# A change to a kernel

A Trainium2 kernel in raw Bass. Each change is traced through the code before it is run; then its result is given, and at the end why.

## The inputs

From the reference program:

~~~python
kernel_name = 'mk_conv_preact_d2_conv_nchw512_r4_cc65c7'
~~~

The reference program's inputs, by name, type and shape:

~~~text
x: float32 [32, 128, 16, 16]
L0_conv_grid1: float32 [128, 12]
L0_conv_base_w1: float32 [16, 128]
L0_conv_spline_w1: float32 [16, 128, 8]
L0_conv_scaler1: float32 [16, 128]
L0_conv_grid2: float32 [16, 12]
L0_conv_base_w2: float32 [128, 16]
L0_conv_spline_w2: float32 [128, 16, 8]
L0_conv_scaler2: float32 [128, 16]
L1_conv_w_pw1: float32 [256, 128]
L1_conv_w_pw2: float32 [128, 256]
L1_conv_star_scale: float32 [1]
L1_conv_star_bias: float32 [1]
L1_conv_rw_fc1_w: float32 [64, 128, 1, 1]
L1_conv_rw_fc1_b: float32 [64]
L1_conv_rw_conv_w: float32 [64, 64, 1, 1]
L1_conv_rw_conv_b: float32 [64]
L1_conv_rw_fc2_w: float32 [1024, 64, 1, 1]
L1_conv_rw_fc2_b: float32 [1024]
L1_conv_sp_fc1_w: float32 [64, 128, 3, 3]
L1_conv_sp_fc1_b: float32 [64]
L1_conv_sp_fc2_w: float32 [1024, 64, 3, 3]
L1_conv_sp_fc2_b: float32 [1024]
L1_conv_complex_weights: float32 [16, 9, 4, 2]
L1_conv_spatial_weights: float32 [16, 16, 4]
~~~

## The kernel

This version passes the check below. Parts that the changes do not touch are left out, as marked.

~~~python
from contextlib import ExitStack
import numpy as np
import concourse.bass as bass
from concourse import mybir
F32 = mybir.dt.float32
F16 = mybir.dt.float16
BF16 = mybir.dt.bfloat16
I32 = mybir.dt.int32
ALU = mybir.AluOpType
ACT = mybir.ActivationFunctionType
AX = mybir.AxisListType.X
P = 128
NB = 32
C = 128
SIDE = 16
HW = SIDE * SIDE
MED = 2 * C
NF = 4
HID = 64
TAPS = 9
PAD = SIDE + 2
KH = 16
KNOTS = 12
ORDER = 3
NK = KNOTS - 1 - ORDER
GROUP = 4
EPS = 1e-5
FMAX = 3.4028235e38
IT = 4
NIT = NB // IT
PAIRS = 5
GROUPS = 6
LEFT_PART = [0, 0, 0, 1, 1, 2]
RIGHT_PART = [0, 1, 2, 0, 1, 0]
X_CHUNKS = 8
HALF = NB // 2
def pair_tap(p):
    return min(2 * p, TAPS - 2)
def slots():
    inner = range(1, SIDE // 2)
    half = SIDE // 2
    found = [((0, 0), (0, half)), ((half, 0), (half, half))]
    for first in (0, 1):
        for ky in range(first, SIDE, 2):
            found += [((ky, kx), (ky, kx)) for kx in inner]
        for ky in range(first, half, 2):
            if ky:
                found += [((ky, kx), (ky, kx)) for kx in (0, half)]
    assert len(found) == P
    return found
# ... lines 51 to 78 left out
class Steps:
    def __init__(self, eng, sem):
        self.eng, self.sem, self.base, self.n = eng, sem, 0, 0
    def did(self, ins):
        ins.then_inc(self.sem, 1)
        self.n += 1
    def settle(self):
        self.eng.wait_ge(self.sem, self.base + self.n)
    def then(self, ins):
        self.did(ins)
        self.settle()
    def enter(self, start, i, per):
        self.base, self.n = start + i * per, 0
    def leave(self, start, rounds, per):
        assert self.n == per, self.n
        self.base, self.n = start + rounds * per, 0
EARLY = {"ident": P, "group": P, "grid1": KNOTS, "spline1": NK * KH, "base1": KH, "scaler1": KH}
KAN2 = {"grid2": KNOTS, "spline2": NK * C, "base2": C, "scaler2": C}
LATER = {"conv": TAPS * HID, "rw1": HID, "pw1": MED, "rwc": P, "pw2": MED, "logit_bias": 16, "hidden_bias": 3,
         "star": 2, "forward": 4 * 64, "inverse": 2 * P, "pixel_filters": 2 * NF}
SYM = {"sym": 4 * 2 * P, "filters": 2 * 2 * NF}
def columns(pack, name):
    lo = sum(list(pack.values())[:list(pack).index(name)])
    return slice(lo, lo + pack[name])
def build(nc, x, early, kan2, later, sym, branch_r, branch_s, out):
    ctx = ExitStack()
    with ctx:
        def sb(name, shape, dt=F32):
            return ctx.enter_context(nc.sbuf_tensor(name, shape, dt))
        def ps(name, shape, dt=F32):
            return ctx.enter_context(nc.psum_tensor(name, shape, dt))
        def sem(name):
            return ctx.enter_context(nc.semaphore(name))
        x_all = sb("x_all", [P, NB, HW])
# ... lines 113 to 117 left out
        def of(tensor, pack, name):
            return tensor[:, columns(pack, name)]
# ... lines 120 to 146 left out
        ident_b = sb("ident_b", [P, P], BF16)
        coef = sb("coef", [P, 4, NB])
        eps = sb("eps", [P, 1])
        filters = sb("filters", [P, 512], BF16)
# ... lines 151 to 167 left out
        k_rhs = sb("k_rhs", [P, NK + 1, NB])
        zpads = sb("zpads", [P, 2, 2, IT, PAD, PAD], F16)
        zpad = [zpads[:, u] for u in range(2)]
        z32 = sb("z32", [P, IT, HW])
        r1 = sb("r1", [P, 512])
        s1 = sb("s1", [P, 2, SIDE, SIDE])
        r2 = sb("r2", [P, 2, HW], BF16)
        r2_pair = sb("r2_pair", [P, 2])
        r2_sum = sb("r2_sum", [P, NIT, 2])
        rows = sb("rows", [P, 3, 2, SIDE])
        win = sb("win", [P, 3, 3, NIT, 2])
        win_p = sb("win_p", [P, PAIRS, NB])
        r2_p = sb("r2_p", [HID, NB])
# ... lines 181 to 199 left out
        mixed_pixel = bank[3].rearrange("p (m s) -> p m s", m=2)
        in_x = [sem(f"in_x{n}") for n in range(X_CHUNKS)]
        in_early, in_kan2, in_later, in_sym, in_branch = (sem(n) for n in (
            "in_early", "in_kan2", "in_later", "in_sym", "in_branch"))
        zeroed, const_set, kan_w_ready, inv_ready = (sem(n) for n in ("zeroed", "const_set", "kan_w_ready", "inv_ready"))
        dve_step, pool_step = sem("dve_step"), sem("pool_step")
        max_cols, max_rows, max_diag, max_done, max_ready = (sem(n) for n in (
            "max_cols", "max_rows", "max_diag", "max_done", "max_ready"))
        scaled, split_hi, split_lo = sem("scaled"), sem("split_hi"), sem("split_lo")
        filt_done, filt_copied, filt_cols, filt_ready = (sem(n) for n in ("filt_done", "filt_copied", "filt_cols", "filt_ready"))
        dist_ready, rel_ready, gm_in, gm_out, var_ready, std_ready, kan_in, kan_sig, kan_rhs, kan_done, coef_ready = (
            [sem(f"{name}{half}") for half in range(2)] for name in (
                "dist_ready", "rel_ready", "gm_in", "gm_out", "var_ready", "std_ready", "kan_in", "kan_sig",
                "kan_rhs", "kan_done", "coef_ready"))
        tables_set = sem("tables_set")
        zh_ready, zl_ready, z_kept = sem("zh_ready"), sem("zl_ready"), sem("z_kept")
        rw1_done, conv_done, rwc_done = sem("rw1_done"), sem("conv_done"), sem("rwc_done")
        r1_ready, s1_ready, r2_ready = sem("r1_ready"), sem("s1_ready"), sem("r2_ready")
        r2_kept, win_ready = sem("r2_kept"), sem("win_ready")
        sums_ready, logits_done, copied, turned, soft_in, soft_exp = (sem(n) for n in (
            "sums_ready", "logits_done", "copied", "turned", "soft_in", "soft_exp"))
        rt_ready, rt_dup, rt_done, rt_out = sem("rt_ready"), sem("rt_dup"), sem("rt_done"), sem("rt_out")
        v_done, relu_ready, sq_ready, xp_ready, eo_ready = (sem(n) for n in (
            "v_done", "relu_ready", "sq_ready", "xp_ready", "eo_ready"))
        dft_done, xt_done, w_done, spec_ready, sw_ready = (sem(n) for n in (
            "dft_done", "xt_done", "w_done", "spec_ready", "sw_ready"))
        terms_ready, prod_ready, qt_ready, y_done, y_ready = (sem(n) for n in (
            "terms_ready", "prod_ready", "qt_ready", "y_done", "y_ready"))
        sp_done, sp_added, folded_done, folded_ready, waves_ready, fin_ready, stored = (sem(n) for n in (
            "sp_done", "sp_added", "folded_done", "folded_ready", "waves_ready", "fin_ready", "stored"))
        def one(ap, n):
            if isinstance(n, int):
                return ap[:, n]
            return ap[:, bass.ds(n, 1)].squeeze(1)
        def half_of(half):
            return slice(half * HALF, (half + 1) * HALF)
        kan_bank = [bank[6], bank[7]]
        gm_var, gm_mean, kan_hid, kan_out = ([b[:, n * HALF:(n + 1) * HALF] for b in kan_bank] for n in (0, 2, 4, 6))
        block = ctx.enter_context(nc.Block())
        @block.sync
        def _(sp):
            k = NB // X_CHUNKS
            def load(n):
                sp.dma_start(x_all[:, n * k:(n + 1) * k, :],
                             x[n * k:(n + 1) * k].rearrange("b c h w -> c b (h w)")).then_inc(in_x[n], 16)
            sp.dma_start(early_sb[:, :], early).then_inc(in_early, 16)
# ... lines 246 to 252 left out
            out_v = out.rearrange("b c h w -> c b (h w)")
            with sp.Fori(0, NB) as i:
                sp.wait_ge(fin_ready, i + 1)
                sp.dma_start(one(out_v, i), one(x_all, i)).then_inc(stored, 16)
            sp.wait_ge(stored, 16 * NB)
        @block.gpsimd
        def _(pool):
# ... lines 260 to 266 left out
            pool.tensor_tensor(kan2_t[:, 0:NK, :], kan2_t[:, 0:NK, :],
                               scaler2_sb.unsqueeze(1).broadcast_to([KH, NK, C]), ALU.mult).then_inc(kan_w_ready, 1)
            pool.wait_ge(filt_copied, 1)
            pool.wait_ge(in_later, 16)
# ... lines 271 to 276 left out
            for g in range(GROUPS):
                for branch in range(2):
                    sides = slice(2 * branch, 2 * branch + 2)
                    col = g * 8 + (1 - branch) * NF
                    pool.tensor_copy(f_cols[:, sides, col:col + NF], f_part[:, RIGHT_PART[g], sides, :]).then_inc(filt_cols, 1)
            def places(half, layer):
                n = (C, KH)[layer]
                images = half_of(half)
                pool.wait_ge(inv_ready, 2)
                pool.wait_ge(dist_ready[half], layer + 1)
                for k in range(1, ORDER + 1):
                    m = KNOTS - k
                    pool.tensor_tensor(k_rel[0:n, k - 1, 0:m, images], k_dist[0:n, 0:m, images],
                                       k_inv[0:n, layer, k - 1, 0:m].unsqueeze(2).broadcast_to([n, m, HALF]), ALU.mult).then_inc(rel_ready[half], 1)
            places(0, 0)
            pool.wait_ge(split_hi, 1)
            pool.tensor_tensor(split_l[:, :], split_src, split_h[:, :], ALU.subtract).then_inc(split_lo, 1)
            places(0, 1)
            places(1, 0)
            places(1, 1)
            pool.memset(rt_cols[:, :, :, :], 0.0).then_inc(zeroed, 1)
            def products(i):
                pool.wait_ge(terms_ready, 3 * i + 3)
                if not isinstance(i, int) or i >= 1:
                    pool.wait_ge(y_done, i)
                halved = [t[:, :, :, :].rearrange("p m a (o s) -> p m a o s", o=2) for t in (t_re, t_im)]
                pool.tensor_tensor(prod[:, :, :, 0, :], halved[0][:, :, 0], halved[1][:, :, 1], ALU.subtract).then_inc(prod_ready, 1)
                pool.tensor_tensor(prod[:, :, :, 1, :], halved[0][:, :, 1], halved[1][:, :, 0], ALU.add).then_inc(prod_ready, 1)
            def unfold(i):
                pool.wait_ge(folded_ready, i + 1)
                if not isinstance(i, int) or i >= 1:
                    pool.wait_ge(fin_ready, i)
                pool.tensor_tensor(waves[:, 0, :], folded[:, 0, :], folded[:, 1, :], ALU.add).then_inc(waves_ready, 1)
                pool.tensor_tensor(waves[:, 1, :], folded[:, 0, :], folded[:, 1, :], ALU.subtract).then_inc(waves_ready, 1)
                pool.wait_ge(waves_ready, 2 * i + 2)
                pool.wait_ge(sp_added, i + 1)
                pool.tensor_tensor(one(x_all, i), one(x_all, i), waves[:, :, :].rearrange("p u s -> p (u s)"), ALU.add).then_inc(fin_ready, 1)
            products(0)
            products(1)
            unfold(0)
            with pool.Fori(2, NB) as i:
                products(i)
                unfold(i - 1)
            unfold(NB - 1)
        @block.scalar
        def _(act):
# ... lines 323 to 328 left out
            act.activation(f_res[:, 0:2, :], bank[5][:, 0:2 * NF].rearrange("p (a f) -> p a f", a=2), ACT.Identity).then_inc(filt_copied, 1)
            def deviation(half, n):
                act.wait_ge(const_set, 1)
                act.wait_ge(var_ready[half], n)
                act.activation(small[:, 0, half_of(half)], gm_var[half], ACT.Sqrt, bias=eps[:, 0:1]).then_inc(std_ready[half], 1)
            def sigmoid_sum(half, layer):
                n, sums = ((KH, kan_hid), (C, kan_out))[layer]
                act.wait_ge(kan_done[half], layer + 1)
                act.activation(k_in[0:n, 1, half_of(half)], sums[half][0:n, :], ACT.Sigmoid).then_inc(kan_sig[half], 1)
            def sigmoid_in(half, layer):
                n = (C, KH)[layer]
                act.wait_ge(kan_in[half], layer + 1)
                act.activation(k_in[0:n, 1, half_of(half)], k_in[0:n, 0, half_of(half)], ACT.Sigmoid).then_inc(kan_sig[half], 1)
            deviation(0, 1)
            sigmoid_in(0, 0)
            act.wait_ge(max_ready, 1)
            for n, span in enumerate(spans):
                act.activation(later_sb[:, span], later_sb[:, span], ACT.Identity, scale=w_inv[:, n:n + 1]).then_inc(scaled, 1)
            act.wait_ge(scaled, 3)
            act.activation(split_h[:, :], split_src, ACT.Identity).then_inc(split_hi, 1)
            sigmoid_sum(0, 0)
            sigmoid_in(0, 1)
            act.wait_ge(filt_done, 2)
            act.activation(filters[:, :], bank[4].bitcast(BF16)[:, 0:512], ACT.Identity).then_inc(filt_ready, 1)
            sigmoid_sum(0, 1)
            deviation(0, 2)
            def z_high(it, u):
                if not isinstance(it, int) or it >= 2:
                    act.wait_ge(conv_done, it - 1)
                    act.wait_ge(rw1_done, it - 1)
                    act.wait_ge(z_kept, 2 * it - 2)
                for k in range(IT):
                    b = it * IT + k
                    act.activation(zpad[u][:, 0, k, 1:SIDE + 1, 1:SIDE + 1],
                                   one(x_all, b).rearrange("p (h w) -> p h w", w=SIDE), ACT.Identity,
                                   bias=one(coef[:, 3, :].unsqueeze(2), b),
                                   scale=one(coef[:, 2, :].unsqueeze(2), b)).then_inc(zh_ready, 1)
            def hidden(it, u):
                act.wait_ge(rw1_done, it + 1)
                if not isinstance(it, int) or it >= 1:
                    act.wait_ge(rwc_done, it)
                act.activation(r1[:, :], bank[2 + u], ACT.Relu, bias=bias_col[:, 1:2], scale=w_max[:, 1:2]).then_inc(r1_ready, 1)
                act.wait_ge(conv_done, it + 1)
                if not isinstance(it, int) or it >= 1:
                    act.wait_ge(win_ready, it)
                    act.wait_ge(r2_kept, it)
                act.activation(s1[:, :, :, :].rearrange("p j h w -> p (j h w)"), bank[u], ACT.Relu,
                               bias=bias_col[:, 0:1], scale=w_max[:, 0:1]).then_inc(s1_ready, 1)
                act.wait_ge(rwc_done, it + 1)
                if not isinstance(it, int) or it >= 1:
                    act.wait_ge(r2_ready, 2 * it)
                for j in range(2):
                    act.activation(r2[:, j, :], bank[5 + u][:, j * HW:(j + 1) * HW], ACT.Relu,
                                   bias=bias_col[:, 2:3], accum_out=r2_pair[:, j:j + 1]).then_inc(r2_ready, 1)
            act.wait_ge(zeroed, 2)
            act.wait_ge(coef_ready[0], 1)
            z_high(0, 0)
            z_high(1, 1)
            deviation(1, 1)
            sigmoid_in(1, 0)
            hidden(0, 0)
            sigmoid_sum(1, 0)
            sigmoid_in(1, 1)
            z_high(2, 0)
            sigmoid_sum(1, 1)
            deviation(1, 2)
            act.wait_ge(coef_ready[1], 1)
            with act.Fori(1, 3) as j:
                hidden(2 * j - 1, 1)
                z_high(2 * j + 1, 1)
                hidden(2 * j, 0)
                z_high(2 * j + 2, 0)
            def logits_copy(half):
                act.wait_ge(logits_done, half + 1)
                if half:
                    act.wait_ge(turned, 1)
                act.activation(by_image[:, :, :].rearrange("p s m -> p (s m)"), bank[7 - half], ACT.Identity).then_inc(copied, 1)
            def exponentials(half):
                act.wait_ge(soft_in, half + 1)
                act.activation(logit, logit, ACT.Exp).then_inc(soft_exp, 1)
            def repeated_parts(half):
                for g in range(GROUPS):
                    part = LEFT_PART[g]
                    if g != LEFT_PART.index(part):
                        act.wait_ge(rt_ready, 3 * half + part + 1)
                        act.activation(rt_cols[:, half * HALF:(half + 1) * HALF, :, g * 8:g * 8 + 8].rearrange("p b m c -> p c m b"),
                                       rt_part[part][:, :, :].rearrange("p (c m) b -> p c m b", m=2), ACT.Identity).then_inc(rt_dup, 1)
            def relu_square(i):
                act.wait_ge(v_done, i + 1)
                if not isinstance(i, int) or i >= 1:
                    act.wait_ge(sq_ready, i)
                act.activation(relu_v[:, :], bank[0], ACT.Relu, scale=w_max[:, 2:3]).then_inc(relu_ready, 1)
                act.wait_ge(relu_ready, i + 1)
                if not isinstance(i, int) or i >= 1:
                    act.wait_ge(xp_ready, i)
                act.activation(sq_v[:, :], relu_v[:, :], ACT.Square).then_inc(sq_ready, 1)
            def spectrum(i):
                act.wait_ge(dft_done, i + 1)
                if not isinstance(i, int) or i >= 1:
                    act.wait_ge(terms_ready, 3 * i)
                act.activation(spec[:, :, :, :].rearrange("p m a s -> p (m a s)"), bank[2], ACT.Identity).then_inc(spec_ready, 1)
            def spatial_mix(i):
                act.wait_ge(w_done, i + 1)
                if not isinstance(i, int) or i >= 1:
                    act.wait_ge(qt_ready, i)
                act.activation(swt[:, :, :], mixed_pixel, ACT.Identity).then_inc(sw_ready, 1)
            def route_copy(i):
                act.wait_ge(rt_done, i + 1)
                if not isinstance(i, int) or i >= 1:
                    act.wait_ge(w_done, i)
                act.activation(route[:, :, :], bank[7][:, 0:2 * P].rearrange("p (m c) -> p m c", m=2), ACT.Identity).then_inc(rt_out, 1)
            def y_copy(i):
                act.wait_ge(y_done, i + 1)
                if not isinstance(i, int) or i >= 1:
                    act.wait_ge(folded_done, i)
                act.activation(y_sb[:, :, :].rearrange("p a d -> p (a d)"), bank[1][:, 0:2 * C], ACT.Identity).then_inc(y_ready, 1)
            def folded_copy(i):
                act.wait_ge(folded_done, i + 1)
                if not isinstance(i, int) or i >= 1:
                    act.wait_ge(waves_ready, 2 * i)
                act.activation(folded[:, :, :].rearrange("p u s -> p (u s)"), bank[7][:, 2 * P:], ACT.Identity).then_inc(folded_ready, 1)
            hidden(5, 1)
            logits_copy(0)
            z_high(7, 1)
            hidden(6, 0)
            exponentials(0)
# ... lines 455 to 470 left out
            def round_of(i):
                relu_square(i + 2)
                spectrum(i + 1)
                spatial_mix(i + 1)
                route_copy(i + 2)
                y_copy(i)
                folded_copy(i)
            repeated_parts(1)
            with act.Fori(1, NB - 2) as i:
                round_of(i)
            spectrum(NB - 1)
# ... lines 482 to 487 left out
        def _(dve):
# ... lines 489 to 493 left out
            tt(kan1_t[:, 0:NK, :], kan1_t[:, 0:NK, :],
               scaler1_sb.unsqueeze(1).broadcast_to([C, NK, KH]), ALU.mult).then_inc(kan_w_ready, 1)
            dve.tensor_copy(ident_b[:, :], ident).then_inc(const_set, 1)
            def inverses(layer, n, grid):
                for k in range(1, ORDER + 1):
                    steps.did(tt(k_den[0:n, layer, k - 1, 0:KNOTS - k], grid[:, k:KNOTS], grid[:, 0:KNOTS - k], ALU.subtract))
                steps.settle()
                for k in range(1, ORDER + 1):
                    last = dve.reciprocal(k_inv[0:n, layer, k - 1, 0:KNOTS - k], k_den[0:n, layer, k - 1, 0:KNOTS - k])
                    if k < ORDER:
                        steps.did(last)
                last.then_inc(inv_ready, 1)
# ... lines 506 to 508 left out
            def statistics(n):
                dve.wait_ge(in_x[n], 16)
                for b in range(n * NB // X_CHUNKS, (n + 1) * NB // X_CHUNKS):
                    steps.did(dve.bn_stats(stats[:, b, :], x_all[:, b, :]))
            t0, t1, t2, t3, t4, t5 = (small[:, n, :] for n in range(1, 7))
            def channel_stats(half):
                images = half_of(half)
                m_e, m_o, v_e, v_o = (stats[:, images, n] for n in (1, 4, 2, 5))
                steps.settle()
                steps.did(tt(t0[:, images], m_e, m_o, ALU.add))
                steps.did(tt(t1[:, images], m_e, m_o, ALU.subtract))
                steps.did(tt(t2[:, images], v_e, v_o, ALU.add))
                steps.settle()
                dve.tensor_scalar(mean[:, images], t0[:, images], 0.5, None, ALU.mult).then_inc(gm_in[half], 1)
                steps.then(dve.scalar_tensor_tensor(out=t3[:, images], in0=t1[:, images], scalar=0.25, in1=t1[:, images],
                                                    op0=ALU.mult, op1=ALU.mult))
                steps.did(dve.scalar_tensor_tensor(out=var[:, images], in0=t2[:, images], scalar=1.0 / HW, in1=t3[:, images],
                                                   op0=ALU.mult, op1=ALU.add))
                dve.wait_ge(gm_in[half], 1)
            def group_spread(half, n):
                images = half_of(half)
                dve.wait_ge(gm_out[half], n)
                steps.did(dve.tensor_copy(g_mean[:, images], gm_mean[half]))
                steps.then(tt(t0[:, images], mean[:, images], gm_mean[half], ALU.subtract))
                steps.then(tt(t4[:, images], t0[:, images], t0[:, images], ALU.mult))
                tt(t5[:, images], t4[:, images], var[:, images], ALU.add).then_inc(gm_in[half], 1)
            def inverse_deviation(half, n):
                images = half_of(half)
                dve.wait_ge(std_ready[half], n)
                steps.then(dve.reciprocal(small[:, 7, images], small[:, 0, images]))
            def kan_input(half):
                images = half_of(half)
                inverse_deviation(half, 1)
                steps.then(tt(t1[:, images], t0[:, images], small[:, 7, images], ALU.mult))
                steps.did(tt(nan_mask[:, images], t1[:, images], t1[:, images], ALU.is_equal))
                steps.then(dve.memset(t2[:, images], 0.0))
                steps.then(dve.copy_predicated(t2[:, images], nan_mask[:, images], t1[:, images]))
                dve.tensor_scalar(k_in[:, 0, images], t2[:, images], FMAX, -FMAX, ALU.min, ALU.max).then_inc(kan_in[half], 1)
                dve.wait_ge(kan_in[half], 1)
            def kan_layer(half, layer):
                n, grid = ((C, grid1_sb), (KH, grid2_sb))[layer]
                images = half_of(half)
                s = k_in[0:n, 0, images].unsqueeze(1)
                full = [n, KNOTS, HALF]
                tt(k_dist[0:n, :, images], s.broadcast_to(full), grid.unsqueeze(2).broadcast_to(full), ALU.subtract).then_inc(dist_ready[half], 1)
                dve.wait_ge(dist_ready[half], layer + 1)
                steps.then(dve.tensor_scalar(k_ge[0:n, :, images], k_dist[0:n, :, images], 0.0, None, ALU.is_ge))
                steps.then(dve.scalar_tensor_tensor(out=k_bas[0:n, :, images], in0=k_dist[0:n, 1:KNOTS, images], scalar=0.0,
                                                    in1=k_ge[0:n, 0:KNOTS - 1, images], op0=ALU.is_lt, op1=ALU.mult))
                for k in range(1, ORDER + 1):
                    m = KNOTS - k
                    dve.wait_ge(rel_ready[half], ORDER * layer + k)
                    steps.then(tt(k_t[0:n, 0:m, images], k_rel[0:n, k - 1, 0:m, images], k_bas[0:n, 0:m, images], ALU.mult))
                    steps.then(tt(k_u[0:n, 0:m - 1, images], k_t[0:n, 0:m - 1, images], k_t[0:n, 1:m, images], ALU.subtract))
                    if k < ORDER:
                        steps.then(tt(k_bas[0:n, 0:m - 1, images], k_u[0:n, 0:m - 1, images], k_bas[0:n, 1:m, images], ALU.add))
                    else:
                        tt(k_rhs[0:n, 0:NK, images], k_u[0:n, 0:NK, images], k_bas[0:n, 1:m, images], ALU.add).then_inc(kan_rhs[half], 1)
                dve.wait_ge(kan_sig[half], 1 + 2 * layer)
                tt(k_rhs[0:n, NK, images], k_in[0:n, 0, images], k_in[0:n, 1, images], ALU.mult).then_inc(kan_rhs[half], 1)
            def kan_hidden(half):
                images = half_of(half)
                dve.wait_ge(kan_sig[half], 2)
                tt(k_in[0:KH, 0, images], kan_hid[half][0:KH, :], k_in[0:KH, 1, images], ALU.mult).then_inc(kan_in[half], 1)
                dve.wait_ge(kan_in[half], 2)
            def image_coefficients(half):
                ca, cb = (coef[:, n, half_of(half)] for n in range(2))
                images = half_of(half)
                dve.wait_ge(kan_sig[half], 4)
                steps.then(tt(t1[:, images], k_in[:, 1, images], small[:, 7, images], ALU.mult))
                steps.did(dve.tensor_scalar(ca, t1[:, images], 1.0, None, ALU.add))
                steps.then(dve.scalar_tensor_tensor(out=cb, in0=g_mean[:, images], scalar=-1.0, in1=t1[:, images], op0=ALU.mult, op1=ALU.mult))
                steps.did(tt(t2[:, images], ca, mean[:, images], ALU.mult))
                steps.then(tt(t3[:, images], ca, ca, ALU.mult))
                steps.did(tt(var[:, images], t3[:, images], var[:, images], ALU.mult))
                tt(mean[:, images], t2[:, images], cb, ALU.add).then_inc(gm_in[half], 1)
                dve.wait_ge(gm_in[half], 3)
                steps.settle()
            def z_coefficients(half):
                images = half_of(half)
                ca, cb, cza, czb = (coef[:, n, images] for n in range(4))
                inverse_deviation(half, 2)
                steps.did(tt(cza, ca, small[:, 7, images], ALU.mult))
                steps.then(tt(t1[:, images], cb, g_mean[:, images], ALU.subtract))
                tt(czb, t1[:, images], small[:, 7, images], ALU.mult).then_inc(coef_ready[half], 1)
                dve.wait_ge(coef_ready[half], 1)
            for n in range(X_CHUNKS // 2):
# ... lines 596 to 598 left out
            dve.wait_ge(in_later, 16)
            for n, span in enumerate(spans):
                dve.tensor_reduce(maxima[:, n:n + 1], later_sb[:, span], AX, ALU.max, apply_absolute_value=True).then_inc(max_cols, 1)
            kan_input(0)
# ... lines 603 to 605 left out
            dve.tensor_scalar(maxima_d[:, :], ident[0:3, 0:3], maxima_t[:, 0:1], None, ALU.mult).then_inc(max_diag, 1)
            statistics(4)
            dve.wait_ge(max_done, 1)
            steps.then(dve.tensor_scalar(w_max[:, :], bank[0][:, 256:259], 1e-30, None, ALU.max))
            dve.reciprocal(w_inv[:, :], w_max[:, :]).then_inc(max_ready, 1)
            kan_hidden(0)
            kan_layer(0, 1)
            statistics(5)
            image_coefficients(0)
            statistics(6)
            group_spread(0, 2)
            statistics(7)
            channel_stats(1)
            z_coefficients(0)
            group_spread(1, 1)
            ca, cb, cza, czb = (coef[:, n, :] for n in range(4))
            def z_low(it, u):
                base = it * IT
                for k in range(IT):
                    steps.did(dve.tensor_scalar(z32[:, k, :], one(x_all, base + k), one(cza.unsqueeze(2), base + k),
                                                one(czb.unsqueeze(2), base + k), ALU.mult, ALU.add))
                steps.settle()
                dve.wait_ge(zh_ready, base + IT)
                inner = zpad[u][:, :, :, 1:SIDE + 1, 1:SIDE + 1]
                z4 = z32[:, :, :].rearrange("p k (h w) -> p k h w", w=SIDE)
                tt(inner[:, 1], z4, inner[:, 0], ALU.subtract).then_inc(zl_ready, 1)
                for k in range(IT):
                    steps.did(dve.tensor_scalar(one(x_all, base + k), one(x_all, base + k), one(ca.unsqueeze(2), base + k),
                                                one(cb.unsqueeze(2), base + k), ALU.mult, ALU.add))
                steps.settle()
                dve.wait_ge(zl_ready, it + 1)
                kept = z_all[:, bass.ds(base, IT), :, :] if not isinstance(base, int) else z_all[:, base:base + IT, :, :]
                for part in range(2):
                    dve.tensor_copy(kept[:, :, part, :].rearrange("p k (h w) -> p k h w", w=SIDE),
                                    inner[:, part]).then_inc(z_kept, 1)
            def windows(it):
                dve.wait_ge(s1_ready, it + 1)
                flat = s1[:, :, :, :].rearrange("p j h w -> p (j h) w")
                mid = rows[:, 1, :, :].rearrange("p j h -> p (j h)")
                steps.then(dve.tensor_reduce(mid, flat, AX, ALU.add))
                steps.did(tt(rows[:, 0, :, :], rows[:, 1, :, :], s1[:, :, :, SIDE - 1], ALU.subtract))
                steps.then(tt(rows[:, 2, :, :], rows[:, 1, :, :], s1[:, :, :, 0], ALU.subtract))
                def at(ky):
                    w = win[:, ky]
                    return w[:, :, it, :] if isinstance(it, int) else w[:, :, bass.ds(it, 1), :].squeeze(2)
                steps.then(dve.tensor_reduce(at(1), rows[:, :, :, :], AX, ALU.add))
                steps.did(tt(at(0), at(1), rows[:, :, :, SIDE - 1], ALU.subtract))
                tt(at(2), at(1), rows[:, :, :, 0], ALU.subtract).then_inc(win_ready, 1)
                dve.wait_ge(win_ready, it + 1)
                steps.settle()
                dve.wait_ge(r2_ready, 2 * it + 2)
                dve.tensor_copy(one(r2_sum, it), r2_pair[:, :]).then_inc(r2_kept, 1)
            z_low(0, 0)
            z_low(1, 1)
            kan_input(1)
            kan_layer(1, 0)
            windows(0)
            kan_hidden(1)
            kan_layer(1, 1)
            z_low(2, 0)
            image_coefficients(1)
            group_spread(1, 2)
            z_coefficients(1)
            start = steps.base + steps.n
            per = 2 * (2 * IT + 5)
            with dve.Fori(1, 3) as j:
                steps.enter(start - per, j, per)
                windows(2 * j - 1)
                z_low(2 * j + 1, 1)
                windows(2 * j)
                z_low(2 * j + 2, 0)
            steps.leave(start, 2, per)
            def image_sums(half):
                dve.wait_ge(zeroed, 4)
                if half:
                    dve.wait_ge(logits_done, 1)
                its = slice(half * NIT // 2, (half + 1) * NIT // 2)
                dve.wait_ge(r2_kept, its.stop)
                win_b = win_p[:, :, :].rearrange("p q (n g j) -> p q n g j", g=2, j=2)[:, :, its]
                taps = win[:, :, :, :, :].rearrange("p a b n j -> p (a b) n j")[:, :, its]
                r2_b = r2_p[:, :].rearrange("p (n g j) -> p n g j", g=2, j=2)[:, its]
                for g in range(2):
                    rows_g = slice(HID * g, HID * g + HID)
                    for u in range(2):
                        rows_u = slice(HID * u, HID * u + HID)
                        dve.tensor_scalar(win_b[rows_u, 0:4, :, g, :], taps[rows_g, u:8:2], 1.0 / HW, None, ALU.mult).then_inc(sums_ready, 1)
                    dve.tensor_scalar(win_b[HID:P, 4, :, g, :], taps[rows_g, 8], 1.0 / HW, None, ALU.mult).then_inc(sums_ready, 1)
                    dve.tensor_scalar(r2_b[:, :, g, :], r2_sum[rows_g, its, :], 1.0 / HW, None, ALU.mult).then_inc(sums_ready, 1)
            by_filter = logit.rearrange("p (s f m) b -> p s f (m b)", s=2, f=NF)
            over = [P, 2, NF, 2 * HALF]
            sm = rt_max[:, 0:2, :]
            def logits(half):
                dve.wait_ge(turned, half + 1)
                steps.then(tt(logit, bank[7 - half][:, 0:16 * HALF].rearrange("p (t b) -> p t b", b=HALF),
                              bias_t.unsqueeze(2).broadcast_to([P, 16, HALF]), ALU.add))
                steps.then(dve.tensor_reduce(sm, by_filter.rearrange("p s f q -> p s q f"), AX, ALU.max))
                tt(by_filter, by_filter, sm.unsqueeze(2).broadcast_to(over), ALU.subtract).then_inc(soft_in, 1)
            def routing(half):
                dve.wait_ge(soft_exp, half + 1)
                steps.then(dve.tensor_reduce(sm, by_filter.rearrange("p s f q -> p s q f"), AX, ALU.add))
                steps.then(dve.reciprocal(rt_max[:, 2:4, :], sm))
                steps.then(tt(by_filter, by_filter, rt_max[:, 2:4, :].unsqueeze(2).broadcast_to(over), ALU.mult))
                dve.wait_ge(zeroed, 6)
                if half:
                    dve.wait_ge(rt_dup, 3)
                src = logit
                for part in range(3):
                    g = LEFT_PART.index(part)
                    own = rt_cols[:, half * HALF:(half + 1) * HALF, :, g * 8:g * 8 + 8].rearrange("p b m c -> p c m b")
                    if part < 2:
                        dve.tensor_copy(rt_part[part][:, :, :], src).then_inc(rt_ready, 1)
                        dve.wait_ge(rt_ready, 3 * half + part + 1)
                        steps.did(dve.tensor_copy(own, rt_part[part][:, :, :].rearrange("p (c m) b -> p c m b", m=2)))
                        steps.then(tt(rt_res, src, rt_part[part][:, :, :], ALU.subtract))
                        src = rt_res
                    else:
                        dve.tensor_copy(own, src.rearrange("p (c m) b -> p c m b", m=2)).then_inc(rt_ready, 1)
            def halves(i):
                dve.wait_ge(sq_ready, i + 1)
                if not isinstance(i, int) or i >= 1:
                    dve.wait_ge(xt_done, i)
                dve.tensor_scalar(xp.rearrange("p t m -> p (t m)"), sq_v, star[:, 0:1],
                                  star[:, 1:2], ALU.mult, ALU.add).then_inc(xp_ready, 1)
                dve.wait_ge(xp_ready, i + 1)
                if not isinstance(i, int) or i >= 1:
                    dve.wait_ge(dft_done, i)
                    dve.wait_ge(eo_ready, i)
                steps.did(tt(eo[:, 0, :], xp[:, 0, :], xp[:, 1, :], ALU.add))
                steps.settle()
                tt(eo[:, 1, :], xp[:, 0, :], xp[:, 1, :], ALU.subtract).then_inc(eo_ready, 1)
            def terms(i):
                dve.wait_ge(spec_ready, i + 1)
                dve.wait_ge(w_done, i + 1)
                if not isinstance(i, int) or i >= 1:
                    dve.wait_ge(prod_ready, 2 * i)
                wide_shape = [P, 2, 2, P - 2]
                tt(t_re[:, :, :, 2:P], spec[:, :, :, 2:P], mixed_slot[:, :, 0, 2:P].unsqueeze(2).broadcast_to(wide_shape), ALU.mult).then_inc(terms_ready, 1)
                tt(t_im[:, :, :, 2:P], spec[:, :, :, 2:P], mixed_slot[:, :, 1, 2:P].unsqueeze(2).broadcast_to(wide_shape), ALU.mult).then_inc(terms_ready, 1)
                tt(t_re[:, :, :, 0:2], spec[:, :, :, 0:2], mixed_slot[:, :, :, 0:2], ALU.mult).then_inc(terms_ready, 1)
            def spatial(i):
                dve.wait_ge(sw_ready, i + 1)
                dve.wait_ge(xt_done, i + 1)
                if not isinstance(i, int) or i >= 1:
                    dve.wait_ge(sp_done, i)
                tt(qt[:, :, :], bank[5].rearrange("p (m s) -> p m s", m=2), swt[:, :, :], ALU.mult).then_inc(qt_ready, 1)
            def finish(i):
                dve.wait_ge(sp_done, i + 1)
                tt(one(x_all, i), bank[6][:, 0:HW], one(x_all, i), ALU.add).then_inc(sp_added, 1)
            image_sums(0)
            windows(5)
            z_low(7, 1)
            logits(0)
            windows(6)
            routing(0)
            halves(0)
            windows(7)
            image_sums(1)
            terms(0)
            halves(1)
            spatial(0)
            terms(1)
            logits(1)
            halves(2)
            spatial(1)
            finish(0)
            routing(1)
            def round_of(i):
                terms(i + 1)
                halves(i + 2)
                spatial(i + 1)
                finish(i)
            start = steps.base + steps.n
            with dve.Fori(1, NB - 2) as i:
                steps.enter(start - 1, i, 1)
                round_of(i)
            steps.leave(start, NB - 3, 1)
            terms(NB - 1)
            spatial(NB - 1)
            finish(NB - 2)
            finish(NB - 1)
        @block.tensor
        def _(pe):
            mm = pe.matmul
            def turn(dst, src, n):
                return pe.transpose(dst, src, ident[0:n, 0:n])
# ... lines 791 to 797 left out
            def group_means(half, n):
                pe.wait_ge(gm_in[half], 2 * n - 1)
                mm(gm_mean[half], group, mean[:, half_of(half)], start=True, stop=True).then_inc(gm_out[half], 1)
            def group_variances(half, n):
                pe.wait_ge(gm_in[half], 2 * n)
                mm(gm_var[half], group, small[:, 6, half_of(half)], start=True, stop=True).then_inc(var_ready[half], 1)
            def kan_sums(half, layer):
                n, w, dst, outputs = ((C, kan1_t, kan_hid[half], KH), (KH, kan2_t, kan_out[half], C))[layer]
                pe.wait_ge(kan_w_ready, 2)
                for k in range(NK + 1):
                    if k in (0, NK):
                        pe.wait_ge(kan_rhs[half], 2 * layer + 1 + k // NK)
                    for o in range(0, outputs, 32):
                        outs = slice(o, min(o + 32, outputs))
                        last = mm(dst[outs, :], w[:, k, outs], k_rhs[0:n, k, half_of(half)], start=(k == 0), stop=(k == NK))
                last.then_inc(kan_done[half], 1)
            pe.wait_ge(in_early, 16)
            group_means(0, 1)
            pe.wait_ge(max_cols, 3)
            turn(bank[0][0:3, 128:256], maxima[:, :], P).then_inc(max_rows, 1)
            group_variances(0, 1)
            kan_sums(0, 0)
            pe.wait_ge(max_diag, 1)
            pe.wait_ge(const_set, 3)
            mm(bank[0][:, 256:259], ones[:, :], maxima_d[:, :], start=True, stop=True).then_inc(max_done, 1)
            pe.wait_ge(filt_cols, 2 * GROUPS)
            for n in range(4):
                last = pe.transpose(bank[4].bitcast(BF16)[:, n * P:(n + 1) * P], f_cols[:, n, :], ident_b[:, :])
            last.then_inc(filt_done, 1)
            kan_sums(0, 1)
            group_means(0, 2)
            group_variances(0, 2)
            group_means(1, 1)
            group_variances(1, 1)
            pe.wait_ge(split_lo, 1)
            passes = ((conv_h, 0), (conv_l, 0), (conv_h, 1))
            def pointwise(it, u):
                pe.wait_ge(zl_ready, it + 1)
                if not isinstance(it, int) or it >= 2:
                    pe.wait_ge(r1_ready, it - 1)
                    pe.wait_ge(s1_ready, it - 1)
                    pe.wait_ge(r2_ready, 2 * it - 2)
                for n, (w, part) in enumerate(passes):
                    for g in range(2):
                        last = mm(bank[2 + u][HID * g:HID * g + HID, :], w[:, TAPS, :],
                                  zpad[u][:, part, 2 * g:2 * g + 2, 1:SIDE + 1, 1:SIDE + 1], start=(n == 0), stop=(n == 2))
                last.then_inc(rw1_done, 1)
            def taps(u, n):
                w, part = passes[n]
                for t in range(TAPS):
                    dy, dx = divmod(t, 3)
                    for g in range(2):
                        last = mm(bank[u][HID * g:HID * g + HID, :], w[:, t, :],
                                  zpad[u][:, part, 2 * g:2 * g + 2, dy:dy + SIDE, dx:dx + SIDE],
                                  start=(n == 0 and t == 0), stop=(n == 2 and t == TAPS - 1))
                if n == 2:
                    last.then_inc(conv_done, 1)
            def second_pointwise(it, u):
                pe.wait_ge(r1_ready, it + 1)
                mm(bank[5 + u], rwc_t, r1[:, :], start=True, stop=True).then_inc(rwc_done, 1)
            def branches(it, u):
                pointwise(it, u)
                for n in range(3):
                    taps(u, n)
                second_pointwise(it, u)
            pointwise(0, 0)
            taps(0, 0)
            taps(0, 1)
            kan_sums(1, 0)
            taps(0, 2)
            second_pointwise(0, 0)
            pointwise(1, 1)
            taps(1, 0)
            kan_sums(1, 1)
            taps(1, 1)
            group_means(1, 2)
            taps(1, 2)
            group_variances(1, 2)
            second_pointwise(1, 1)
            with pe.Fori(1, 3) as j:
                branches(2 * j, 0)
                branches(2 * j + 1, 1)
            def logits(half):
                pe.wait_ge(in_branch, 32)
                pe.wait_ge(sums_ready, 8 * (half + 1))
                for p in range(PAIRS):
                    for f in range(NF):
                        mm(bank[7 - half][NB * f:NB * f + NB, 0:MED], win_p[:, p, :], sp_t[:, p, f, :],
                           start=(p == 0), stop=(p == PAIRS - 1))
                for f in range(NF):
                    last = mm(bank[7 - half][NB * f:NB * f + NB, MED:2 * MED], r2_p[:, :], rwf_t[:, f, :], start=True, stop=True)
                last.then_inc(logits_done, 1)
            def turn_logits(half):
                pe.wait_ge(copied, half + 1)
                dst = bank[7 - half][:, 0:16 * HALF].rearrange("p (s f m b) -> p s m f b", s=2, f=NF, m=2)
                pick = ident.rearrange("p (f b) -> p f b", f=NF)[:, :, half * HALF:(half + 1) * HALF]
                for s in range(2):
                    for m in range(2):
                        last = mm(dst[:, s, m], by_image[:, s, m * P:(m + 1) * P], pick, start=True, stop=True)
                last.then_inc(turned, 1)
            logits(0)
            branches(6, 0)
            def expand(i):
                if not isinstance(i, int) or i >= 1:
                    pe.wait_ge(relu_ready, i)
                z = one(z_all, i)
                for t in range(2):
                    cols = slice(t * P, (t + 1) * P)
                    for n, (part, w) in enumerate(((0, pw1_h), (1, pw1_h), (0, pw1_l))):
                        last = mm(bank[0][:, t * MED:(t + 1) * MED], z[:, part, cols], w, start=(n == 0), stop=(n == 2))
                last.then_inc(v_done, 1)
            def transform(i):
# ... lines 910 to 920 left out
                for m in range(2):
                    for t in range(2):
                        last = turn(bank[5][:, m * HW + t * P:m * HW + (t + 1) * P], xp[:, t, m * P:(m + 1) * P], P)
                last.then_inc(xt_done, 1)
            def mix(i):
                pe.wait_ge(rt_out, i + 1)
                if not isinstance(i, int) or i >= 1:
                    pe.wait_ge(terms_ready, 3 * i)
                    pe.wait_ge(sw_ready, i)
                for m in range(2):
                    for side in range(2):
                        last = mm(bank[4 - side][:, m * HW:(m + 1) * HW], route[:, m, :], filters[:, side * HW:(side + 1) * HW],
                                  start=True, stop=True)
                last.then_inc(w_done, 1)
            def turn_route(i):
                if isinstance(i, int) and i == 0:
                    pe.wait_ge(rt_ready, 3)
                    pe.wait_ge(rt_dup, 3)
                if not isinstance(i, int) or i >= 1:
                    pe.wait_ge(rt_out, i)
                if not isinstance(i, int) or i >= 3:
                    pe.wait_ge(folded_ready, i - 2)
                cols = one(rt_cols, i)
                for m in range(2):
                    last = mm(bank[7][:, m * P:(m + 1) * P], cols[:, m, :], ident_b[:, :], start=True, stop=True)
                last.then_inc(rt_done, 1)
            def reduce(i):
                pe.wait_ge(prod_ready, 2 * i + 2)
                if not isinstance(i, int) or i >= 1:
                    pe.wait_ge(y_ready, i)
                for odd in range(2):
                    for m in range(2):
                        last = mm(bank[1][:, odd * C:(odd + 1) * C], prod[:, m, odd].rearrange("p a s -> p (a s)"), pw2_t[:, m, :],
                                  start=(m == 0), stop=(m == 1))
                last.then_inc(y_done, 1)
            def compose(i, turned_routes):
# ... lines 957 to 959 left out
                for m in range(2):
                    last = mm(bank[6][:, 0:HW], pw2_t[:, m, :], qt[:, m, :], start=(m == 0), stop=(m == 1))
                last.then_inc(sp_done, 1)
                pe.wait_ge(y_ready, i + 1)
# ... lines 964 to 970 left out
            pe.wait_ge(z_kept, 2)
            pe.wait_ge(s1_ready, NIT - 1)
            expand(0)
            branches(NIT - 1, 1)
            pe.wait_ge(r2_ready, 2 * NIT - 2)
            transform(0)
            pe.wait_ge(soft_in, 1)
# ... lines 978 to 987 left out
            turn_route(2)
            pe.wait_ge(s1_ready, NIT)
            reduce(0)
            pe.wait_ge(soft_in, 2)
            compose(0, 3)
            def round_of(i):
                expand(i + 2)
                transform(i + 1)
                mix(i + 1)
                turn_route(i + 2)
                reduce(i)
                compose(i, i + 3)
# ... lines 1000 to 1011 left out
def packed(pack, rows, parts):
    assert list(parts) == list(pack)
    flat = [np.reshape(parts[name], (rows, pack[name])) for name in pack]
    return np.ascontiguousarray(np.concatenate(flat, axis=1))
# ... lines 1016 to 1046 left out
def kernel(**inputs):
    import concourse.bacc as bacc
    from concourse.bass_utils import run_bass_kernel_spmd
    nc = bacc.Bacc("TRN2", target_bir_lowering=False, num_devices=1)
    arrays, args = {}, []
    for name, a in layout(inputs).items():
        arrays[f"in_{name}"] = a = np.ascontiguousarray(a)
        args.append(nc.dram_tensor(f"in_{name}", a.shape, mybir.dt.from_np(a.dtype), kind="ExternalInput").ap())
    args.append(nc.dram_tensor("out_0", (NB, C, SIDE, SIDE), F32, kind="ExternalOutput").ap())
    build(nc, *args)
    r = run_bass_kernel_spmd(nc, [arrays], core_ids=[0])
    return r.results[0]["out_0"]
~~~

## The check

Each version is built for the chip and then run in the instruction-level simulator with its race detector on. The run must end, and the outputs must be finite and agree with the reference within bounds. A version can fail by a data race, a semaphore race, a deadlock, NaN or inf, wrong values, a read of memory that it has not written, or a refusal by the build. The simulator fills memory that was never written with NaN and refuses most reads of bytes that still belong to an earlier tile.

## Change 1, to the kernel above

~~~diff
--- before.py
+++ after.py
@@ -212,6 +212,7 @@
                 "dist_ready", "rel_ready", "gm_in", "gm_out", "var_ready", "std_ready", "kan_in", "kan_sig",
                 "kan_rhs", "kan_done", "coef_ready"))
         tables_set = sem("tables_set")
+        x1_ready = sem("x1_ready")
         zh_ready, zl_ready, z_kept = sem("zh_ready"), sem("zl_ready"), sem("z_kept")
         rw1_done, conv_done, rwc_done = sem("rw1_done"), sem("conv_done"), sem("rwc_done")
         r1_ready, s1_ready, r2_ready = sem("r1_ready"), sem("s1_ready"), sem("r2_ready")
@@ -289,12 +290,23 @@
                     pool.tensor_tensor(k_rel[0:n, k - 1, 0:m, images], k_dist[0:n, 0:m, images],
                                        k_inv[0:n, layer, k - 1, 0:m].unsqueeze(2).broadcast_to([n, m, HALF]), ALU.mult).then_inc(rel_ready[half], 1)
             places(0, 0)
+            places(0, 1)
             pool.wait_ge(split_hi, 1)
             pool.tensor_tensor(split_l[:, :], split_src, split_h[:, :], ALU.subtract).then_inc(split_lo, 1)
-            places(0, 1)
             places(1, 0)
+            def residual(it):
+                pool.wait_ge(zl_ready, it + 1)
+                images = slice(it * IT, it * IT + IT) if isinstance(it, int) else bass.ds(it * IT, IT)
+                for n, op in enumerate((ALU.mult, ALU.add)):
+                    pool.tensor_tensor(x_all[:, images, :], x_all[:, images, :],
+                                       coef[:, n, images].unsqueeze(2).broadcast_to([P, IT, HW]), op).then_inc(x1_ready, 1)
+                    if n == 0:
+                        pool.wait_ge(x1_ready, 2 * it + 1)
+            residual(0)
             places(1, 1)
             pool.memset(rt_cols[:, :, :, :], 0.0).then_inc(zeroed, 1)
+            with pool.Fori(1, NIT) as it:
+                residual(it)
             def products(i):
                 pool.wait_ge(terms_ready, 3 * i + 3)
                 if not isinstance(i, int) or i >= 1:
@@ -341,13 +353,13 @@
                 act.activation(k_in[0:n, 1, half_of(half)], k_in[0:n, 0, half_of(half)], ACT.Sigmoid).then_inc(kan_sig[half], 1)
             deviation(0, 1)
             sigmoid_in(0, 0)
+            sigmoid_sum(0, 0)
+            sigmoid_in(0, 1)
             act.wait_ge(max_ready, 1)
             for n, span in enumerate(spans):
                 act.activation(later_sb[:, span], later_sb[:, span], ACT.Identity, scale=w_inv[:, n:n + 1]).then_inc(scaled, 1)
             act.wait_ge(scaled, 3)
             act.activation(split_h[:, :], split_src, ACT.Identity).then_inc(split_hi, 1)
-            sigmoid_sum(0, 0)
-            sigmoid_in(0, 1)
             act.wait_ge(filt_done, 2)
             act.activation(filters[:, :], bank[4].bitcast(BF16)[:, 0:512], ACT.Identity).then_inc(filt_ready, 1)
             sigmoid_sum(0, 1)
@@ -383,9 +395,9 @@
             act.wait_ge(zeroed, 2)
             act.wait_ge(coef_ready[0], 1)
             z_high(0, 0)
-            z_high(1, 1)
             deviation(1, 1)
             sigmoid_in(1, 0)
+            z_high(1, 1)
             hidden(0, 0)
             sigmoid_sum(1, 0)
             sigmoid_in(1, 1)
@@ -618,7 +630,7 @@
             channel_stats(1)
             z_coefficients(0)
             group_spread(1, 1)
-            ca, cb, cza, czb = (coef[:, n, :] for n in range(4))
+            cza, czb = coef[:, 2, :], coef[:, 3, :]
             def z_low(it, u):
                 base = it * IT
                 for k in range(IT):
@@ -629,10 +641,6 @@
                 inner = zpad[u][:, :, :, 1:SIDE + 1, 1:SIDE + 1]
                 z4 = z32[:, :, :].rearrange("p k (h w) -> p k h w", w=SIDE)
                 tt(inner[:, 1], z4, inner[:, 0], ALU.subtract).then_inc(zl_ready, 1)
-                for k in range(IT):
-                    steps.did(dve.tensor_scalar(one(x_all, base + k), one(x_all, base + k), one(ca.unsqueeze(2), base + k),
-                                                one(cb.unsqueeze(2), base + k), ALU.mult, ALU.add))
-                steps.settle()
                 dve.wait_ge(zl_ready, it + 1)
                 kept = z_all[:, bass.ds(base, IT), :, :] if not isinstance(base, int) else z_all[:, base:base + IT, :, :]
                 for part in range(2):
@@ -656,18 +664,18 @@
                 dve.wait_ge(r2_ready, 2 * it + 2)
                 dve.tensor_copy(one(r2_sum, it), r2_pair[:, :]).then_inc(r2_kept, 1)
             z_low(0, 0)
-            z_low(1, 1)
             kan_input(1)
             kan_layer(1, 0)
-            windows(0)
+            z_low(1, 1)
             kan_hidden(1)
             kan_layer(1, 1)
+            windows(0)
             z_low(2, 0)
             image_coefficients(1)
             group_spread(1, 2)
             z_coefficients(1)
             start = steps.base + steps.n
-            per = 2 * (2 * IT + 5)
+            per = 2 * (IT + 5)
             with dve.Fori(1, 3) as j:
                 steps.enter(start - per, j, per)
                 windows(2 * j - 1)
@@ -767,6 +775,7 @@
             logits(1)
             halves(2)
             spatial(1)
+            dve.wait_ge(x1_ready, 2 * NIT)
             finish(0)
             routing(1)
             def round_of(i):
@@ -813,9 +822,9 @@
                 last.then_inc(kan_done[half], 1)
             pe.wait_ge(in_early, 16)
             group_means(0, 1)
+            group_variances(0, 1)
             pe.wait_ge(max_cols, 3)
             turn(bank[0][0:3, 128:256], maxima[:, :], P).then_inc(max_rows, 1)
-            group_variances(0, 1)
             kan_sums(0, 0)
             pe.wait_ge(max_diag, 1)
             pe.wait_ge(const_set, 3)
@@ -860,18 +869,14 @@
                 for n in range(3):
                     taps(u, n)
                 second_pointwise(it, u)
-            pointwise(0, 0)
-            taps(0, 0)
-            taps(0, 1)
+            branches(0, 0)
             kan_sums(1, 0)
-            taps(0, 2)
-            second_pointwise(0, 0)
             pointwise(1, 1)
             taps(1, 0)
+            taps(1, 1)
             kan_sums(1, 1)
-            taps(1, 1)
+            taps(1, 2)
             group_means(1, 2)
-            taps(1, 2)
             group_variances(1, 2)
             second_pointwise(1, 1)
             with pe.Fori(1, 3) as j:
~~~

### Trace

1. Hunks in order.
- A semaphore `x1_ready` is added.
- Pool: `places(0, 1)` moves ahead of the `split_hi` wait. `residual(it)` is new and reads and writes `x_all` and reads `coef` rows 0 and 1. `residual(0)` sits before `places(1, 1)`, and trips 1..7 follow the `rt_cols` memset.
- ACT: `sigmoid_sum(0, 0)` and `sigmoid_in(0, 1)` move ahead of the `max_ready` wait. `z_high(1, 1)` moves behind `sigmoid_in(1, 0)`.
- DVE: `z_low` loses its in-place `x_all` update. `z_low(1, 1)` and `windows(0)` move later. `per` becomes `2 * (IT + 5)`. A wait `x1_ready >= 2 * NIT` precedes `finish(0)`.
- PE: `group_variances(0, 1)` moves ahead of the `max_cols` wait. `branches(0, 0)` is whole before `kan_sums(1, 0)`. `taps(1, 1)` precedes `kan_sums(1, 1)`, and `taps(1, 2)` precedes `group_means(1, 2)`.

2. Can Pool overwrite `x_all` while an older reader is busy? `residual(0)` waits `zl_ready >= 1`. That increment is on `tt(inner[:, 1], z4, inner[:, 0], ...)`, which DVE issues after `steps.settle()` (its four `z32` reads of images 0..3 complete) and after `dve.wait_ge(zh_ready, base + IT)` (the four ACT reads complete). The statistics were settled in `channel_stats(1)`. For it=4, `zl_ready >= 5` implies `zh_ready >= 20` and images 16..19 read by both. For it=7 the wait is 8, images 28..31. ACT's later `z_high` reads other images. The wait on `zl_ready` closes it.

3. Are `coef` rows 0 and 1 complete when Pool reads them? Half 0 is written in `image_coefficients(0)`, which ends in `steps.settle()` well before `z_low(0, 0)`. Half 1 is first needed at it=4; `z_low(4, 0)` lies in the DVE loop at j=2, behind `image_coefficients(1)` and its settle. Trips 1..3 read columns 4..15 while DVE may write 16..31, so the bytes are disjoint.

4. Within `residual`, the add reads what the multiply wrote. `pool.wait_ge(x1_ready, 2 * it + 1)` supplies the wait between the two. Could another increment meet that wait? Before it=1's wait only three increments have been issued, and 3 is required, so every one must have landed. At it=7 it is 15 of 15. The total is 16, which equals `2 * NIT`.

5. Who reads the new `x_all` next? `finish(i)` reads and writes it on DVE, always after the wait for 16. `unfold` on Pool touches it after `sp_added >= i + 1`, behind `finish(i)`. The stores wait on `fin_ready`. The spectral branch reads `z_all`, not `x_all`. All printed consumers are behind the wait.

6. Operands: Pool sees SBUF fp32 only, in shape [128, 4, 256], with a broadcast second input; `coef[:, n, images]` is [128, 4] before `unsqueeze(2)`. The dynamic `bass.ds(it * IT, IT)` has the form used for `kept`. No PSUM operand enters Pool. Multiply then add in fp32 matches the removed `tensor_scalar` arithmetic.

7. Step counting: `windows` makes mid, rows 0, rows 2, at(1), at(0), which is 5. `z_low` now makes 4. Two of each give 18 = `2 * (4 + 5)`. At j=1 the base is `start - 18 + 18 = start`; after two rounds `leave` sets `start + 36`. The removed block's settle guarded only the removed writes; `z32` is settled earlier, and the `zl_ready` wait before the copies remains. The names `ca, cb` dropped at outer level are rebound locally where used.

8. Early-phase cycle? ACT now blocks in `sigmoid_sum(0, 0)` on `kan_done[0] >= 1`, then in `sigmoid_in(0, 1)` on `kan_in[0] >= 2`. PE gives the first after `group_variances(0, 1)` (gm_in 2), the `max_cols` turn, and `kan_rhs`. DVE reaches `kan_hidden(0)` after `max_done`, which PE issues after `kan_sums(0, 0)`, `max_diag` and `const_set`. None needs ACT's scaling. `kan_hidden(0)` gets `kan_sig[0] = 2` and raises `kan_in[0]` to 2; ACT proceeds. Pool's `places(0, 1)` needs `dist_ready[0] >= 2`, from `kan_layer(0, 1)`, which wants Pool's `rel_ready` and `kan_sig` 3, not `split_lo`. Lines 596 to 605 of DVE are partly unseen; only their effect through the printed semaphores is used.

9. Bank 6 there: ACT reads `kan_hid[0]` after `kan_done`. PE's next write of bank 6 is `kan_sums(0, 1)`, behind `kan_rhs[0]` 3, which follows `kan_sig` 2 and DVE's own read. `group_variances(0, 1)` waits `gm_in[0] >= 2`, behind DVE's settled reads of `gm_mean`. Bank 0's turn still precedes `max_rows`.

10. Second-half cycle? By hand: ACT does `z_high(0, 0)`; DVE does `z_low(0, 0)`, `zl_ready` 1. ACT does `deviation(1, 1)`, so `kan_input(1)` proceeds; `sigmoid_in(1, 0)` makes `kan_sig[1]` 1. Pool's `places(1, 0)` feeds `kan_layer(1, 0)`. `z_high(1, 1)` has no reuse wait. PE runs `branches(0, 0)`, paired with ACT's `hidden(0, 0)` through `r1_ready` and `rwc_done`, then `kan_sums(1, 0)`. DVE finishes `z_low(1, 1)` (`zh_ready` 8), then `kan_hidden(1)` on `kan_sig` 2.

11. Continuing: Pool is past `residual(0)`, since `zl_ready` is 1, so `places(1, 1)` serves `kan_layer(1, 1)`. PE's `pointwise(1, 1)` has `zl_ready` 2, then two taps, then `kan_sums(1, 1)`. `windows(0)` has `s1_ready` 1 and `r2_ready` 2. `z_high(2, 0)` needs `z_kept >= 2`, `conv_done >= 1` and `rw1_done >= 1`, all met. `sigmoid_sum(1, 1)` yields `kan_sig[1]` 4, and `image_coefficients(1)` releases `group_means(1, 2)`; PE's `taps(1, 2)` has no wait. `coef_ready[1]` then lets `hidden(1, 1)` give `r1_ready` 2 to `second_pointwise(1, 1)`. No cycle.

12. Does the Pool loop starve a waiter? The memset of `rt_cols` precedes it, so `zeroed` 4 and 6 do not depend on trips 1..7. `residual(7)` needs `z_low(7, 1)`, which DVE issues before `logits(0)`. `terms(1)` needs `products(0)`, right after the loop; DVE waits `x1_ready` 16 only after `spatial(1)`, when all `zl_ready` are out.

13. Bank 7: ACT's `sigmoid_sum(1, 1)` read is finished before `gm_in[1]` 3 admits `group_means(1, 2)`. The accumulation of taps in bank 1 is interrupted only by banks 7 writes, so no `has_written` bits of it are cleared; the Trainium skill's PSUM page limits the clearing to the bank written. `second_pointwise(1, 1)` in bank 6 follows `r1_ready` 2, long after half 0's readers.

14. Weighing: no fault survives. The riskiest access is Pool's in-place write of `x_all`, closed before by `zl_ready` and after by `dve.wait_ge(x1_ready, 2 * NIT)`. The residue is aliasing in omitted allocations. The forecast is that the version passes.

Verdict before the run: it passes the check (chance of passing: 90 in 100).

### Result

The version passed the check.

## Why change 1 passed

A near version deadlocked:

~~~text
DeadlockException: Deadlock detected!
simulate(): machine quiescent with 26 timeline(s) still parked — deadlock:
  core 0 I-1022: parked on SemWait { wait: SyncWait { sync_type: semaphore, id: 138, ant_name: Some("gm_out1"), wait_mode: sem_ge_imm, wait_value: Some(2), wait_reg: None }, receive_overhead_ns: 7 }
  core 0 I-1844: parked on SemWait { wait: SyncWait { sync_type: semaphore, id: 161, ant_name: Some("r1_ready"), wait_mode: sem_ge_imm, wait_value: Some(2), wait_reg: None }, receive_overhead_ns: 29 }
[cut]
~~~

From that version to this one:

~~~diff
--- before.py
+++ after.py
@@ -877,7 +877,7 @@
             kan_sums(1, 1)
             taps(1, 2)
-            second_pointwise(1, 1)
             group_means(1, 2)
             group_variances(1, 2)
+            second_pointwise(1, 1)
             with pe.Fori(1, 3) as j:
                 branches(2 * j, 0)
~~~

The place that could most easily break is PE's queue around image group 1. Program order there is `taps(1, 2)`, `group_means(1, 2)`, `group_variances(1, 2)`, `second_pointwise(1, 1)`.

The last one waits `r1_ready >= 2`. ACT issues that increment in `hidden(1, 1)`, behind `deviation(1, 2)` (needs `var_ready[1]` 2) and `act.wait_ge(coef_ready[1], 1)`. DVE raises `coef_ready[1]` in `z_coefficients(1)`, after `group_spread(1, 2)` has waited `gm_out[1] >= 2`, which only PE's `group_means(1, 2)` gives. So both group matmuls must stand ahead of `second_pointwise(1, 1)`, and they do.

The near version put `second_pointwise(1, 1)` in front of them. Its message shows both ends: I-1844 parked on `r1_ready` for 2, which matches that wait, and I-1022 parked on `gm_out1` for 2, which matches DVE's `group_spread(1, 2)`. The rest is cut, so ACT's parked wait is not shown; likely it is in `deviation(1, 2)`.

The rule comes from the code: the wait PE stands at could be met only by work behind it in the same queue. The run confirms it. The kernel before the change also kept both group calls ahead of `second_pointwise(1, 1)`.

On a chip. No chip run of this version is shown, and a pass in the simulator leaves that open.

The trace in hindsight. Step 11 decided it: `image_coefficients(1)` releases `group_means(1, 2)`, PE's `taps(1, 2)` has no wait, and `coef_ready[1]` then lets `hidden(1, 1)` bring `r1_ready` to 2. That is the chain the near version closes into a cycle, though the step does not say that swapping the PE calls would.

Step 3 has one false detail: it puts `z_low(4, 0)` in the DVE loop at j=2, but the call `z_low(2 * j + 2, 0)` reaches it=4 at j=1. It still lies behind `image_coefficients(1)` and its settle, so the step's conclusion holds. Recounted: `per` is 2 * (4 + 5) = 18, `x1_ready` ends at 16, and `it=7` waits 15 with 15 issued.

Step 8 leaned on left-out DVE lines, step 12 partly on unseen `zeroed` increments, and step 14 left aliasing in omitted allocations open. The pass settles these for the simulator run.

To carry over. When calls on one engine's queue are reordered, follow each wait back through the other engines to the instruction that raises it, and check that no link needs an instruction placed later on the waiting engine's own queue.
